# A change to a kernel

A Trainium2 kernel in raw Bass. Each change is traced through the code before it is run; then its result is given, and at the end why.

## The inputs

From the reference program:

~~~python
kernel_name = 'mk_early_fusion_embed_d2_tok_img768_r4_f64e65'
~~~

The reference program's inputs, by name, type and shape:

~~~text
x: float32 [8, 2, 128, 128]
x_txt: int32 [8, 128]
mask_BS_i2_0: int32 [8, 128]
L0_tok_proj_w: float32 [192, 512]
L0_tok_proj_b: float32 [192]
L0_tok_pos_emb: float32 [1, 64, 192]
L0_txt_token_table: float32 [8000, 192]
L0_txt_segm_table: float32 [3, 192]
L0_attn_W_biv: float32 [192, 192]
L0_attn_b_biv: float32 [192]
L0_attn_W_decay: float32 [1, 192]
L0_attn_b_decay: float32 [1]
L0_attn_W_in: float32 [192, 192]
L0_attn_b_in: float32 [192]
L0_ffn_router_w: float32 [192, 8]
L0_ffn_router_b: float32 [8]
L0_ffn_w1: float32 [8, 192, 288]
L0_ffn_b1: float32 [8, 288]
L0_ffn_w2: float32 [8, 288, 192]
L0_ffn_b2: float32 [8, 192]
L1_attn_qkv_w: float32 [576, 192]
L1_attn_proj_w: float32 [192, 192]
L1_attn_proj_b: float32 [192]
L1_ffn_ln_gamma: float32 [192]
L1_ffn_ln_beta: float32 [192]
L1_ffn_router_w: float32 [192, 8]
L1_ffn_w1: float32 [8, 192, 768]
L1_ffn_w2: float32 [8, 768, 192]
~~~

## The kernel

This version passes the check below. Parts that the changes do not touch are left out, as marked.

~~~python
from contextlib import ExitStack
import numpy as np
import concourse.bass as bass
from concourse import mybir
F32 = mybir.dt.float32
BF16 = mybir.dt.bfloat16
I32 = mybir.dt.int32
U32 = mybir.dt.uint32
ALU = mybir.AluOpType
ACT = mybir.ActivationFunctionType
AX = mybir.AxisListType.X
P = 128
B, NPATCH, NTXT, D = 8, 64, 128, 192
T = NPATCH + NTXT
NTOK = B * T
# ... lines 16 to 18 left out
NK = D // KC
# ... lines 20 to 22 left out
NCH = 4
NE = 8
TOPK = 2
NA = TOPK * NJ
# ... lines 27 to 33 stand in the diff
TCH = 64
NCHUNK = T // TCH
PBLK = (8,) * 7
PAIRS = sum(PBLK)
PAIR0 = T - 2 * PAIRS
RING = 4
NV = 2
C1 = 3.140625
C2 = np.pi - C1
MAGIC = 1.5 * 2.0 ** 23
C_ID, C_TRI, C_ONE, C_IOTA, C_MASK = 0, P, 2 * P, 3 * P, 4 * P
# ... lines 45 to 56 left out
def build(nc, x, out):
    ctx = ExitStack()
    with ctx:
        def sb(name, shape, dt=F32):
            return ctx.enter_context(nc.sbuf_tensor(name, shape, dt))
        def sem(name):
            return ctx.enter_context(nc.semaphore(name))
        class Chain:
            def __init__(self, eng, s):
                self.eng, self.sem, self.n = eng, s, 0
            def __call__(self, ins):
# ... lines 68 to 74 stand in the diff
        ident = con[:, C_ID:C_ID + P]
        iota = con[:, C_IOTA:C_IOTA + P]
        sinpos = sb("sinpos", [P, D])
        bp = sb("bp", [P, 2, D])
        h = sb("h", [P, NJ, D])
        xn = sb("xn", [P, NJ, D])
# ... lines 81 to 97 left out
        gb = sb("gb", [KC, 3, NK])
        sd2 = sb("sd2", [P, 2, NJ])
        rs2 = sb("rs2", [P, 2, NJ])
        nm2 = sb("nm2", [P, 2, NJ])
# ... lines 102 to 108 stand in the diff
        ix = sb("ix", [P, NJ, 8], U32)
        ex = sb("ex", [P, NJ, NE + 2])
        idxf = sb("idxf", [P, NJ, 2])
        oh = sb("oh", [P, 2, NJ, NE])
        msk = sb("msk", [P, 2, NE, NJ])
        gate = sb("gate", [P, 2, NJ])
        gate2 = sb("gate2", [P, NJ, TOPK])
# ... lines 116 to 127 left out
        gs = sb("gs", [P, 32])
# ... lines 129 to 131 left out
        xTs = sb("xTs", [P, 2, NK, P])
# ... lines 133 to 135 left out
        def carve(reg, n):
            nonlocal o
            o += n
            return reg[:, o - n:o]
        mraw = carve(reg1, T * NCH * 12)
        Mt = mraw.rearrange("p (t a r c) -> p t a r c", a=NCH, r=3, c=4)
        Mf = mraw.rearrange("p (t a e) -> p e a t", a=NCH, e=12)
        hist = carve(reg1, (T + 1) * NCH * 4).rearrange("p (t a c) -> p t a c", a=NCH, c=4)
        biv = carve(reg1, 3 * NCH * T).rearrange("p (c a t) -> p c a t", c=3, a=NCH)
        dec = carve(reg1, NCH * T).rearrange("p (a t) -> p a t", a=NCH)
        U = NCH * TCH
        def unit(v, n):
            return v.rearrange("p (c a t) -> p c a t", c=n, a=NCH)
        class Buffers:
            def __init__(self, front, back):
                at = 0
                def take(v, n):
                    nonlocal at
                    at += n * U
                    return unit(v[:, at - n * U:at], n)
# ... lines 156 to 160 left out
        prod = carve(reg1, NCH * 12)
        negI = carve(reg1, P)
        LW = P + 2 * NE
        idw = carve(reg1, 3 * LW).rearrange("p (c w) -> p c w", c=3)
        basew = carve(reg1, NCH * 3 * 2 * NE).rearrange("p (t c w) -> p t c w", t=NCH, c=3)
        ODD = (0, 8, 24, 41)
        NODD = ODD[-1]
        podd = carve(reg1, 17 * 48).rearrange("p (i a r c) -> p i a r c", a=NCH, r=3, c=4)
# ... lines 169 to 175 stand in the diff
            return v[:, first * 48:(first + n) * 48].rearrange("p (i a r c) -> p i a r c", a=NCH, r=3, c=4)
        term = [[of_pairs(reg3, (3 * b + k) * PBLK[0], PBLK[0]) for k in range(3)] for b in range(2)]
        comp = [of_pairs(a1f, sum(PBLK[:b]), n) for b, n in enumerate(PBLK[:6])]
        comp += [of_pairs(setA.v.rearrange("p c a t -> p (c a t)"), 0, PBLK[6])]
        PAIR_BANK = (5, 6, 7, 4, 5, 6, 7)
        dodd = of_pairs(setA.trig.rearrange("p c a t -> p (c a t)"), 0, PAIRS - NODD)
        assert o <= NR1
        o = 0
        w1b = carve(reg1, NE * W1R).rearrange("p (e f) -> p e f", e=NE)
        w2b = carve(reg1, NE * (HID1 // HC1) * D).rearrange("p (e c n) -> p e c n", e=NE, n=D)
        o = 0
        patchT = carve(reg1, 4 * PD).rearrange("p (k t) -> p k t", k=4)
        projT = carve(reg1, 4 * D).rearrange("p (k n) -> p k n", k=4)
        lab = carve(reg1, B * NTXT)[0:NSEG, :].bitcast(I32)
        lab2 = carve(reg1, B * NTXT)[0:NSEG, :].bitcast(I32)
        lab3 = carve(reg1, B * NTXT)[0:NSEG, :].bitcast(I32)
        ohl = carve(reg1, B * NTXT)[0:NSEG, :]
        zero = a1[:, 0, :]
        o = NE * W1R + NE * (HID1 // HC1) * D
        xT3 = carve(reg1, NJ * D).rearrange("p (q n) -> p q n", n=3 * P)
        qkvw = carve(reg1, 3 * WQ).rearrange("p (v n) -> p v n", v=3)
        prn = carve(reg1, NK * D)[0:KC, :].rearrange("p (k n) -> p k n", k=NK)
        assert o <= NR1
        w1r = xT[:, :, :].rearrange("p k t -> p (k t)")[:, 0:2 * W1R].rearrange("p (b f) -> p b f", b=2)
        NR2 = NE * NK * HID0 + NE * (HID0 // HC0) * D
        reg2 = sb("reg2", [P, NR2])
        o = 0
        w1a = carve(reg2, NE * NK * HID0)[0:KC + 1, :].rearrange("p (e k f) -> p e k f", e=NE, k=NK)
        w2a = carve(reg2, NE * (HID0 // HC0) * D)[0:KC + 1, :].rearrange("p (e c n) -> p e c n", e=NE, n=D)
        o = 0
        qT = carve(reg2, NK * NTOK)[0:KC, :].rearrange("p (g t) -> p g t", g=NK)
        kb = carve(reg2, NJ * D).rearrange("p (j n) -> p j n", j=NJ)
        vb = carve(reg2, NJ * NK * KV).rearrange("p (j n) -> p j n", n=KV)
# ... lines 209 to 214 stand in the diff
            "p (a v q) -> p a v q", a=NA, v=NV)
        attT = reg3[0:KC + 1, 0:NK * NTOK].rearrange("p (g t) -> p g t", g=NK)
        att = a1
        o = 0
        hact = carve(reg3, HID1)
        hTs = carve(reg3, HID1)
# ... lines 221 to 227 stand in the diff
        ld_ffn0 = sem("ld_ffn0"); ld_attn = sem("ld_attn"); ld_ffn1 = sem("ld_ffn1"); ld_rt = sem("ld_rt")
        zero_ready = sem("zero_ready"); zero_done = sem("zero_done");
        ids_ready = sem("ids_ready"); ohl_ready = sem("ohl_ready")
# ... lines 231 to 250 left out
        xd_written = sem("xd_written")
# ... lines 252 to 254 left out
        slot_ready = sem("slot_ready"); oneP_ready = sem("oneP_ready"); oneS_ready = sem("oneS_ready")
        inv_mm = sem("inv_mm")
        route_done = sem("route_done"); idx2_ready = sem("idx2_ready")
# ... lines 258 to 264 stand in the diff
        kv_mm = sem("kv_mm"); k_ev = sem("k_ev"); v_ev = sem("v_ev"); q_mm = sem("q_mm"); q_ev = sem("q_ev")
        bb_ready = sem("bb_ready"); bias_mm = sem("bias_mm"); rwg_ready = sem("rwg_ready")
        st_mm = sem("st_mm"); st_ev = sem("st_ev"); nd_mm = sem("nd_mm"); att_ready = sem("att_ready")
# ... lines 268 to 270 left out
        block = ctx.enter_context(nc.Block())
        NPAIR = NJ // 2
        NBP = B // 2
        SLOTS = 32
        NGRP = T // SLOTS
        ring = [bank[2 + b][:, :].rearrange("p (t a c) -> p t a c", a=NCH, c=4) for b in range(2)]
        def slot(i):
# ... lines 278 to 283 stand in the diff
        UB = [2, 3, 4, 5, 6, 7, 0, 1, 4, 5, 6, 7]
        RECIP_AT = 18
        XT_BASE = {1: 0, 2: NPAIR, 3: NPAIR + 2}
# ... lines 287 to 296 left out
        def ln_cols(n, g):
            if n == 3:
                return slice(*ACC[g])
            if n == 2:
                return slice(GROUPS[2][g][0], GROUPS[2][g][-1] + 1)
            m = len(GROUPS[n][0])
            return slice(m * g, m * g + m)
        def tok_rows(dram, first=0):
            return dram[first:first + NTOK, :].rearrange("(j p) n -> p j n", p=P)
# ... lines 306 to 325 left out
        def turns_of(act, link, c):
            S = sets[c]
            act.wait_ge(th_ready, c + 1)
            link(nc.scalar.activation(S.yy[:, 0], S.th[:, 1], ACT.Identity, bias=con[:, C_MAGIC:C_MAGIC + 1],
                                      scale=float(1.0 / np.pi)))
            link(nc.scalar.activation(S.yy[:, 0], S.yy[:, 0], ACT.Identity, bias=con[:, C_MAGIC + 1:C_MAGIC + 2]))
            nc.scalar.activation(S.nn[:, 0], S.yy[:, 0], ACT.Copy, scale=-C1)
            nc.scalar.activation(S.nn[:, 1], S.yy[:, 0], ACT.Copy, scale=-C2).then_inc(turns_ready, 1)
        def trig_of(act, link, c):
# ... lines 335 to 338 left out
            nc.scalar.activation(S.trig[:, 2], S.trig[:, 1], ACT.Sin, bias=con[:, C_HPI:C_HPI + 1],
# ... lines 340 to 345 left out
        def turns(l, i):
            return l * sum(1 for n in range(NT) if n % RING == i % RING) + i // RING
        def wait_scatters(eng, l):
            for s in range(RING):
                eng.wait_ge(scat[s], 16 * (sum(1 for i in range(NT) if i % RING == s) * (l + 1)))
        def load_acc(eng, p):
            wait_scatters(eng, 0)
            buf = (xn, a1)[p]
            rows = tok_rows(ybuf, p * NTOK)
            for g, ab in enumerate(ACC):
                js = slice(*ab)
                eng.dma_start(buf[:, js, :], rows[:, js, :]).then_inc(acc_ld[g], 16)
        @block.sync
        def _(sp):
            sp.dma_start(projT, x["projT"].rearrange("(k p) n -> p k n", p=P)).then_inc(ld_patch, 16)
            for q in range(2):
                ts = slice(q * PD // 2, (q + 1) * PD // 2)
                sp.dma_start(patchT[:, :, ts], x["patchT"].rearrange("(k p) t -> p k t", p=P)[:, :, ts]
                             ).then_inc(ld_half[q], 16)
            sp.dma_start(con[:, :], x["consts"]).then_inc(ld_con, 16)
# ... lines 366 to 368 left out
            for k in range(NK):
                rows = slice(k * KC, (k + 1) * KC)
# ... lines 371 to 376 left out
            sp.dma_start(gb2[:, :, :], x["gb2"]).then_inc(ld_rt, 16)
# ... lines 378 to 380 left out
            sp.dma_start(xd[0][NTOK:ROWS, :], zero).then_inc(zero_done, 16)
            sp.dma_start(xd[1][NTOK:ROWS, 0:D], zero).then_inc(zero_done, 16)
            sp.dma_start(xd[1][NTOK:ROWS, D:D2], zero[:, 0:D2 - D]).then_inc(zero_done, 16)
# ... lines 384 to 389 left out
            for g in range(3):
                js = slice(4 * g, 4 * g + 4)
                sp.wait_ge(xn_ready, NJ + 4 * g + 4)
                sp.dma_start(tok_rows(xd[0])[:, js, :], xn[:, js, :]).then_inc(xd_written, 16)
            sp.dma_start(qkvw[:, 0, :], x["qkvT"][0:P, :]).then_inc(ld_attn, 16)
            sp.dma_start(qkvw[:, 1, :], x["qkvT"][D - P:D, :]).then_inc(ld_attn, 16)
            sp.dma_start(qkvw[0:64, 2, :], x["qkvT"][P:D, :]).then_inc(ld_attn, 16)
            sp.dma_start(qkvw[64:P, 2, :], x["qkvT"][0:64, :]).then_inc(ld_attn, 16)
# ... lines 398 to 413 stand in the diff
            wait_scatters(sp, 1)
        @block.gpsimd
        def _(pool):
# ... lines 417 to 421 left out
            for b in range(B):
                pool.indirect_dma_start(xn[:, NPJ + b, :], None, x["table"],
                                        bass.IndirectOffsetOnAxis(ap=ids2[:, b:b + 1], axis=0)
# ... lines 425 to 491 left out
            def expert_dma(l):
                def gather(i):
                    if i >= RING:
                        pool.wait_ge(tx_ev if l else tx_mm, l * NT + i - RING + 1)
                    pool.indirect_dma_start(xs[:, i % RING, 0:(D, D2)[l]], None, xd[l],
                                            bass.IndirectOffsetOnAxis(ap=idxs[:, i:i + 1], axis=0)
                                            ).then_inc(xs_ready[i % RING], 16)
                def scatter(i):
                    pool.wait_ge(y_ev, l * NT + i + 1)
                    if l == 0:
                        pool.indirect_dma_start(ybuf, bass.IndirectOffsetOnAxis(ap=idx2[:, i:i + 1], axis=0),
                                                ys[:, i % RING, :], None).then_inc(scat[i % RING], 16)
                        return
                    if i:
                        pool.wait_ge(scat[(i - 1) % RING], 16 * (turns(l, i - 1) + 1))
                    pool.indirect_dma_start(out, bass.IndirectOffsetOnAxis(ap=idxs[:, i:i + 1], axis=0),
                                            ys[:, i % RING, :], None, compute_op=ALU.add).then_inc(scat[i % RING], 16)
                pool.wait_ge(xd_written, 16 * (3, 6)[l])
# ... lines 510 to 539 left out
        def _(act):
# ... lines 541 to 550 left out
            def ln_std(n, g):
# ... lines 552 to 557 left out
                nc.scalar.activation(sd2[:, 0, js] if n == 4 else std[:, js], mv[:, js, 1], ACT.Sqrt,
                                     bias=con[:, C_EPS:C_EPS + 1]).then_inc(std_ready, 1)
# ... lines 560 to 600 left out
            def bivectors(g):
                for cc in range(3):
                    u = 4 * g + cc
                    act.wait_ge(proj_mm, u + 1)
                    nc.scalar.activation(biv[64:P, cc, :, NPATCH:T],
                                         bank[UB[u]][0:64, :].rearrange("p (a t) -> p a t", a=NCH),
                                         ACT.Copy).then_inc(ev_biv, 1)
            def xt_evac(q):
                act.wait_ge(xt_psum, q + 1)
                col = 256 * (q % NPAIR)
                nc.scalar.activation(xT[0:KC, :, col:col + 256],
                                     bank[q % 2][0:KC, :].rearrange("p (k t) -> p k t", k=NK),
                                     ACT.Copy).then_inc(xT_ready, 1)
# ... lines 614 to 619 left out
            nc.scalar.activation(negI, ident, ACT.Copy, scale=-1.0).then_inc(neg_ready, 1)
# ... lines 621 to 626 left out
            nc.scalar.activation(setA.rd[:, 0], chunk(dec, 0), ACT.Copy, scale=2.0).then_inc(rd_ready, 1)
# ... lines 628 to 650 left out
            nc.scalar.activation(lgx[:, NPJ:NJ, :], bank[0][:, 0:n].rearrange("p (j e) -> p j e", e=NE), ACT.Copy)
            nc.scalar.activation(rsum[:, :, :], bank[0][:, n:n + 2 * NE].rearrange("p (v e) -> p v e", v=2),
                                 ACT.Copy).then_inc(rsum_ready, 1)
# ... lines 654 to 659 left out
            def keep_diagonal(c):
                act.wait_ge(asm_mm, 4 * (c - 1) + 1)
                nc.scalar.activation(entries(c, slice(0, 6, 5)),
                                     bank[4][:, :].rearrange("p (e a t) -> p e a t", e=2, a=NCH), ACT.Copy)
                nc.scalar.activation(entries(c, slice(10, 11)),
                                     bank[7][:, 0:U].rearrange("p (e a t) -> p e a t", e=1, a=NCH),
                                     ACT.Copy).then_inc(diag_ev, 1)
            def keep_off(c):
                for r, (bk, sl) in enumerate(((5, slice(1, 5, 3)), (6, slice(6, 10, 3)), (4, slice(2, 9, 6)))):
                    act.wait_ge(asm_mm, 4 * (c - 1) + 2 + r)
                    nc.scalar.activation(entries(c, sl), bank[bk][:, :].rearrange("p (e a t) -> p e a t", e=2, a=NCH),
                                         ACT.Copy).then_inc(off_ev, 1)
# ... lines 672 to 674 left out
            def keep_states(g):
                end = SLOTS * (g + 1)
                read = 2 * (end if end <= PAIR0 else PAIR0 + (end - PAIR0) // 2) + (1 if g + 1 < NGRP else 0)
                for half in range(2):
                    act.wait_ge(scan_self[half], read)
                if g + 1 < NGRP:
                    nc.scalar.activation(hist[:, SLOTS * g + 1:end + 1], ring[g % 2], ACT.Copy).then_inc(hist_copied, 1)
                else:
                    act.wait_ge(odd_mult, 1)
                    nc.scalar.activation(hist[:, SLOTS * g + 2:end + 1:2], ring[g % 2][:, 1:SLOTS:2],
                                         ACT.Copy).then_inc(hist_copied, 1)
            def keep_pairs(b):
                act.wait_ge(pair_mm, b + 1)
                nc.scalar.activation(comp[b].rearrange("p i a r c -> p (i a r c)"), bank[PAIR_BANK[b]][:, 0:48 * PBLK[b]],
                                     ACT.Copy).then_inc(pair_ready, 1)
# ... lines 690 to 716 left out
            def route_share(l):
                act.wait_ge(slot_ready, l + 1)
                for half in range(2):
                    a0, a1_ = half * NAACT // 2, (half + 1) * NAACT // 2
# ... lines 721 to 724 left out
                    nc.scalar.activation(oneA[:, a0:a1_, :], oneA[:, a0:a1_, :], ACT.Relu,
                                         bias=con[:, C_ONE:C_ONE + 1], scale=-1.0).then_inc(oneS_ready, 1)
            def experts(l, func, hid):
                def nonlin(i, p):
                    act.wait_ge(g1_mm, l * NT + i + 1)
                    if hid == HID0:
                        nc.scalar.activation(hact[:, 0:hid], bank[2][:, 0:hid], func).then_inc(act_done, 1)
                    else:
                        half = hid // 2
# ... lines 734 to 756 stand in the diff
                                     bank[TB[ch]][:, 0:3 * LW].rearrange("p (c w) -> p c w", c=3)[:, :, 0:P].rearrange(
                                         "p c (a n) -> p a c n", a=2), ACT.Copy).then_inc(h_added, 1)
            ln_std(2, 1)
# ... lines 760 to 765 left out
            def xt3_evac(q):
                act.wait_ge(xt_psum, XT_BASE[3] + q + 1)
                nc.scalar.activation(xT3[:, q, :], bank[q % 2][:, 0:3 * P], ACT.Copy).then_inc(xT_ready, 1)
            def v_evac(g):
                act.wait_ge(kv_mm, 2 * g + 2)
                for a in range(2):
                    ps = bank[4 + a][:, 0:2 * DL].rearrange("p (j n) -> p j n", j=2)
                    c = slice(3 * a, 3 * a + 7, 6) if g == 0 else slice(6 * g - 5 + a, 6 * g - 1 + a, 3)
                    nc.scalar.activation(lgx[:, c, :], ps[:, :, D:DL], ACT.Copy).then_inc(l3_ev, 1)
                    nc.scalar.activation(vb4[:, 4 * g + a:4 * g + 4:2, :, 0:KC],
                                         ps[:, :, 0:D].rearrange("p j (a n) -> p j a n", a=NK),
                                         ACT.Copy).then_inc(v_ev, 1)
# ... lines 778 to 788 left out
            def att_evac(i):
                act.wait_ge(at_mm, i + 1)
                t = NPJ + 2 * i
                nc.scalar.activation(attT[0:KC, :, t * P:(t + 2) * P],
                                     bank[5][0:KC, :].rearrange("p (g t) -> p g t", g=NK), ACT.Copy).then_inc(at_ev, 1)
                nc.scalar.activation(attT[0:KC, :, i * P:(i + 1) * P],
                                     bank[6][0:KC, 0:2 * P].rearrange("p (g t) -> p g t", g=NK),
                                     ACT.Copy).then_inc(at_ev, 1)
# ... lines 797 to 810 left out
            nc.scalar.activation(h[:, i, :], b0[:, 0:D], ACT.Copy)
            link(nc.scalar.activation(h[:, t:t + 2, :], b1[:, 0:2 * DL].rearrange("p (j n) -> p j n", j=2)[:, :, 0:D],
                                      ACT.Copy))
# ... lines 814 to 817 left out
            experts(1, ACT.Silu, HID1)
        @block.vector
        def _(dve):
# ... lines 821 to 823 left out
            V.memset(xTs[KC:KC + 1, :, 1, :], 1.0).then_inc(ones_ready, 1)
# ... lines 825 to 833 left out
            V.tensor_scalar(ohl, lab2, con[0:NSEG, C_PART:C_PART + 1], None, ALU.is_equal).then_inc(ohl_ready, 1)
            dve.wait_ge(ld_pos, 64)
            link(V.tensor_tensor(bp[:, 0, :], bp[:, 0, :], bp[:, 1, :], ALU.add))
            def ln_start(n, g, src, ahead=0):
# ... lines 838 to 941 left out
            def product(t, entries, s, half):
                ch = slice(2 * half, 2 * half + 2)
                if s:
                    dve.wait_ge(scan_self[half], 2 * s)
                V.tensor_tensor(prodv[:, ch], entries[:, ch], slot(t)[:, ch].unsqueeze(2).to_broadcast([P, 2, 3, 4]),
                                ALU.mult).then_inc(scan_self[half], 1)
            def total(t, s, half):
                ch = slice(2 * half, 2 * half + 2)
                dve.wait_ge(scan_self[half], 2 * s + 1)
                V.tensor_reduce(slot(t)[:, ch, 0:3], prodv[:, ch], AX, ALU.add).then_inc(scan_self[half], 1)
# ... lines 952 to 991 left out
            for half in range(2):
                dve.wait_ge(scan_self[half], 2 * (PAIR0 + PAIRS) - 2)
# ... lines 994 to 999 left out
            V.tensor_reduce(hist[:, i0 + 1:T:2, :, 0:3], dodd, AX, ALU.add).then_inc(odd_ready, 1)
# ... lines 1001 to 1008 left out
            def route(l):
# ... lines 1010 to 1051 left out
                V.tensor_tensor_scan(msk[:, 1].rearrange("p e j -> p (e j)"), con[:, C_RST:C_RST + NE * NJ],
# ... lines 1053 to 1059 left out
                if l == 1:
                    link(V.tensor_tensor(sm[:, 0, :], gate[:, 0, :], gate[:, 1, :], ALU.add))
                    link(V.reciprocal(sm[:, 1, :], sm[:, 0, :]))
                    V.tensor_tensor(gate2[:, 0:NPJ, :].rearrange("p i k -> p k i"), gate[:, :, 0:NJ:3],
                                    sm[:, 1:2, 0:NJ:3].to_broadcast([P, 2, NPJ]), ALU.mult)
                    trios = "p k (i v) -> p k i v"
                    V.tensor_tensor(gate2[:, NPJ:NJ, :].rearrange("p (i v) k -> p k i v", v=2),
# ... lines 1067 to 1071 left out
                link(V.tensor_tensor(cmpv, bank[7][:, 192:192 + NE].unsqueeze(2).to_broadcast(b8),
                                     con[:, C_THR:C_THR + NJ].unsqueeze(1).to_broadcast(b8), ALU.is_gt))
                link(V.tensor_reduce(te[:, 0, 1:NE + 1], cmpv, AX, ALU.add))
                link(V.tensor_tensor_scan(te[:, 1, :], con[:, C_ONE:C_ONE + NE + 1], te[:, 0, :], 0.0,
# ... lines 1076 to 1108 left out
                slot_v, pad, fold, row = (rt[:, q, 0:32] for q in range(4))
                link(V.tensor_reduce(slot_v, inv[:, :, 0:2], AX, ALU.add))
                V.tensor_scalar(pad, slot_v, 0.0, con[:, C_PAD:C_PAD + 1], ALU.is_equal, ALU.mult)
                link(V.tensor_scalar(fold, slot_v, float(NTOK + 1), float(-NTOK), ALU.is_ge, ALU.mult))
                link(V.scalar_tensor_tensor(out=row, in0=pad, scalar=-1.0, in1=fold, op0=ALU.add, op1=ALU.add))
                link(V.tensor_tensor(idxs[:, :], slot_v, row, ALU.add))
                if l == 0:
                    dve.sem_inc(route_done, 1)
                    link(V.tensor_scalar(pad, slot_v, 0.0, None, ALU.is_equal))
                    link(V.tensor_tensor(pad, pad, con[:, C_PADQ:C_PADQ + 32], ALU.mult))
# ... lines 1119 to 1121 left out
                    dve.sem_inc(route_done, 1)
                    V.tensor_scalar(sel[:, 1, :], slot_v, float(NTOK + 1), None, ALU.is_ge)
                    link(V.tensor_scalar(sel[:, 0, :], slot_v, float(NTOK + 1), None, ALU.is_lt))
            def experts(l, hid, hc):
# ... lines 1126 to 1143 stand in the diff
                                  w1b.rearrange("p e f -> p (e f)")[:, bass.ds(e * W1R, W1R // 2)]
                                  ).then_inc(w1r_dve, 1)
                def evac_h(i):
                    dve.wait_ge(th_mm, l * NT + i + 1)
                    V.tensor_copy(hTs[0:hc, 0:nhc * P], bank[4][0:hc, 0:nhc * P]).then_inc(th_ev, 1)
                def evac_y(i):
                    s = i % RING
                    dve.wait_ge(g2_mm, l * NT + i + 1)
                    if i >= RING:
                        dve.wait_ge(scat[s], 16 * turns(l, i))
# ... lines 1154 to 1161 stand in the diff
                    if l:
                        copy_w(p, p)
                    evac_x(p, p)
                for i in range(NT):
                    if l == 0:
                        evac_h(i)
                    if i + 2 < NT:
                        evac_x(i + 2, i % 2)
                        if l:
                            copy_w(i + 2, i % 2)
                    evac_y(i)
            route(0)
            V.memset(hTs[KC:KC + 1, 0:3 * P], 1.0)
            experts(0, HID0, HC0)
            V.tensor_scalar(xTs[0:KC, 0, 0, :], con[0:KC, C_ONE:C_ONE + P], gb[:, 1, 0:1], None, ALU.mult)
            V.tensor_scalar(xTs[0:KC, 0, 1, :], con[0:KC, C_ONE:C_ONE + P], gb[:, 1, 1:2], None, ALU.mult)
            for k in range(NK):
                V.tensor_scalar(xTs[0:KC, 1, k, :], con[0:KC, C_ONE:C_ONE + P], gb[:, 2, k:k + 1], None, ALU.mult)
# ... lines 1180 to 1185 left out
            V.tensor_copy(colb[:, :], con[:, C_TOK1:C_TOK1 + NA])
# ... lines 1187 to 1190 left out
            for g, ab in enumerate(ACC):
                dve.wait_ge(acc_ld[g], 16 * 2)
                for k, y in ((0, xn), (1, a1)):
# ... lines 1194 to 1212 left out
            def state(i):
# ... lines 1214 to 1216 left out
                for a in range(2):
                    ins = V.tensor_tensor(kvm[:, i % 2, 2 * a:2 * a + 2],
                                          bank[a][0:KC, 0:2 * KV].rearrange("p (g n) -> p g n", g=NK),
                                          con[0:KC, C_MASK:C_MASK + KV].unsqueeze(1).to_broadcast([KC, NK, KV]),
                                          ALU.mult)
                ins.then_inc(st_ev, 1)
            def ratio(i):
# ... lines 1224 to 1232 left out
                for lo, n, ps, dst in ((0, 2, pat, att[:, i:i + 1, :]), (2, 4, txt, att[:, t:t + 2, :])):
                    V.tensor_tensor(dst.rearrange("p j (a n e) -> p (j a) n e", n=hg, e=HD),
# ... lines 1235 to 1328 left out
            experts(1, HID1, HC1)
        @block.tensor
        def _(pe):
            MM = nc.tensor.matmul
            def keep_busy(n, bk):
                for _ in range(n):
                    MM(bank[bk][:, :], con[:, 0:P // 2].bitcast(BF16), con[:, 0:2 * P].bitcast(BF16), start=True, stop=True)
            def rows(k, biased=True):
                return KC + 1 if (k == NK - 1 and biased) else KC
# ... lines 1338 to 1355 left out
            def t_pair(n, q):
                m = XT_BASE[n]
                src, cols = xn, (2 * q, 2 * q + 1)
                if n == 2:
                    src = h
# ... lines 1361 to 1365 left out
                if n == 3:
                    two = xn[:, 2 * q:2 * q + 2, :].rearrange("p j n -> p (j n)")
                    for v in range(3):
                        ins = nc.tensor.transpose(bank[q % 2][:, v * P:(v + 1) * P], two[:, v * P:(v + 1) * P], ident)
                    ins.then_inc(xt_psum, 1)
                    return
                for k in range(NK):
                    for jj in range(2):
                        ins = nc.tensor.transpose(bank[q % 2][0:KC, (2 * k + jj) * P:(2 * k + jj + 1) * P],
                                                  src[:, cols[jj], k * KC:(k + 1) * KC], ident)
# ... lines 1376 to 1384 left out
            def ranks(l):
# ... lines 1386 to 1388 left out
                MM(bank[7][:, 96:192], con[:, C_TRI:C_TRI + P], tile_c, start=True, stop=False)
                MM(bank[7][:, 96:192], con[:, C_ONE:C_ONE + P], upto_c, start=False, stop=True)
                MM(bank[7][:, 192:192 + NE], con[:, C_ONE:C_ONE + P], msk[:, 1, :, NJ - 1],
                   start=True, stop=True).then_inc(rank_mm, 1)
                half = NAACT // 2
                order = [*range(NAACT, NAP[l]), *range(half), *range(NAP[l], NA), *range(half, NAACT)]
                keep_busy((16, 14)[l], 2)
                pe.wait_ge(oneB_ready, l + 1)
                for n, a in enumerate(order):
                    if a < NAACT:
                        pe.wait_ge(oneS_ready, 2 * l + a // half + 1)
# ... lines 1400 to 1404 left out
                             oneB[:, a, 0:NV, :].rearrange("p v q -> p (v q)"),
                             start=(n == 0), stop=(n == NA - 1))
                ins.then_inc(inv_mm, 1)
# ... lines 1408 to 1415 stand in the diff
                    s = i % RING
                    pe.wait_ge(xs_ready[s], 16 * (turns(l, i) + 1))
                    if l == 0:
                        for k in range(NK):
# ... lines 1420 to 1427 stand in the diff
                    if l == 0:
                        for k in range(NK):
                            r = rows(k, biased)
                            ins = MM(bank[2][:, 0:hid], xTs[0:r, p, k, :],
                                     w1v[0:r, bass.ds(e * (NK * hid) + k * hid, hid)],
                                     start=(k == 0), stop=(k == NK - 1))
                        ins.then_inc(g1_mm, 1)
# ... lines 1435 to 1450 stand in the diff
                    for c in range(nhc):
                        ins = nc.tensor.transpose(bank[4][0:hc, c * P:(c + 1) * P], hact[:, c * hc:(c + 1) * hc], ident)
                    ins.then_inc(th_mm, 1)
                def g2(i, p, e):
                    if l == 0:
# ... lines 1456 to 1478 stand in the diff
                        t_h(i)
                    if i + 1 < NT:
                        g1(i + 1, (i + 1) % 2, nxt)
                    g2(i, i % 2, e)
                    e = nxt
# ... lines 1484 to 1518 left out
            for k in range(NK):
                MM(bank[0][:, n:n + NE], con[0:KC, C_ONE:C_ONE + P], rw0[0:KC, k, :], start=(k == 0), stop=(k == NK - 1))
# ... lines 1521 to 1523 left out
            def assemble(c):
                S = sets[c]
                def pair_of(bk, n=2):
                    return bank[bk][:, 0:n * U].rearrange("p (e a t) -> p e a t", e=n, a=NCH)
# ... lines 1528 to 1532 left out
                for bk, n in ((4, 2), (7, 1)):
                    MM(pair_of(bk, n), negI, dec2(c, n), start=True, stop=False)
                    MM(pair_of(bk, n), ident, S.cs[:, 0:1].to_broadcast([P, n, NCH, TCH]), start=False, stop=False)
                pe.wait_ge(sqv_ready, c)
                MM(pair_of(4), ident, S.sq[:, 0:2], start=False, stop=True)
                MM(pair_of(7, 1), ident, S.sq[:, 2:3], start=False, stop=True).then_inc(asm_mm, 1)
                pe.wait_ge(vv_ready, c)
                for r, (bk, minus) in enumerate(((5, 0), (6, 0), (4, 1))):
                    if r == 2:
                        pe.wait_ge(diag_ev, c)
                    MM(pair_of(bk), ident, S.vv[:, r:r + 1].to_broadcast([P, 2, NCH, TCH]), start=True, stop=False)
# ... lines 1544 to 1546 left out
                    for e in range(2):
                        ins = MM(pair_of(bk)[:, e], negI if e == minus else ident, S.qk[:, s], start=False, stop=(e == 1))
                    ins.then_inc(asm_mm, 1)
            def patches_back():
                pe.wait_ge(hist_copied, NPATCH // SLOTS)
                for q in range(2):
                    for c in range(3):
                        for a in range(2):
                            ins = MM(bank[q][NPATCH * a:NPATCH * (a + 1), c * P:(c + 1) * P],
                                     hist[:, 1:NPATCH + 1, 2 * q + a, c], ident, start=True, stop=True)
# ... lines 1557 to 1614 left out
            def kv_mms(g):
# ... lines 1616 to 1626 left out
                def halves(r, w):
                    for a in range(2):
                        rs = slice(64 * a, 64 * a + 64)
# ... lines 1630 to 1641 left out
            def q_mms(g):
# ... lines 1643 to 1646 left out
                def half(m):
# ... lines 1648 to 1652 left out
                for m in range(2):
                    for a in range(2):
                        rs = slice(64 * a, 64 * a + 64)
# ... lines 1656 to 1756 left out
            experts(1, HID1, HC1, w1b, w2b, False)
def constants():
    c = np.zeros((P, NCONST), np.float32)
    p = np.arange(P)
    c[:, C_ID:C_ID + P] = np.eye(P)
    c[:, C_TRI:C_TRI + P] = (p[:, None] < p[None, :]).astype(np.float32) - 1.0
    c[:, C_ONE:C_ONE + P] = 1.0
    e = np.arange(KC)
    c[:KC, C_MASK:C_MASK + KC] = e[:, None] // HD == e[None, :] // HD
    c[:KC, C_MASK + KC:C_MASK + KV] = e[:, None] // HD == np.arange(KC // HD)[None, :]
    c[:, C_IOTA:C_IOTA + P] = p[None, :]
    c[:, C_THR:C_THR + NJ] = P * np.arange(NJ)[None, :]
    c[:, C_RST:C_RST + NE * NJ] = (np.arange(NE * NJ) % NJ != 0)[None, :]
    c[:, C_TOK:C_TOK + NA] = P * np.arange(NA)[None, :]
    c[:, C_PAD] = NTOK + 1 + p
    c[:, C_PADQ:C_PADQ + 32] = TOPK * NTOK + 1 + P * np.arange(32)[None, :] + p[:, None]
    c[:, C_EPS] = EPS
    c[:, C_HPI] = np.pi / 2
# ... lines 1775 to 1778 left out
    order = np.array([j for i in range(B // 2) for j in (i, NPJ + 2 * i, NPJ + 2 * i + 1)])
    c[:, C_TOK1:C_TOK1 + NA] = P * np.concatenate([order, NJ + order])[None, :]
    pos = np.arange(NTXT, dtype=np.float32)[:, None]
    i = np.arange(D, dtype=np.float32)[None, :]
    angle = pos / np.power(np.float32(10000.0), (np.floor(i / np.float32(2.0)) * np.float32(2.0) / np.float32(D)))
    sinpos = np.where(np.arange(D) % 2 == 0, np.sin(angle), np.cos(angle)).astype(np.float32)
    return c, sinpos
def kernel(**inp):
    import concourse.bacc as bacc
    from concourse.bass_utils import run_bass_kernel_spmd
    a = {k: np.asarray(v) for k, v in inp.items()}
    con, sinpos = constants()
    arr = {"consts": con, "sinpos": sinpos}
    n = 128 // 16
    patches = a["x"].reshape(B, 2, n, 16, n, 16).transpose(0, 1, 2, 4, 3, 5).reshape(B * NPATCH, PD).T
    arr["patchT"] = patches
    arr["projT"] = a["L0_tok_proj_w"].T
    arr["projb"] = a["L0_tok_proj_b"].reshape(D)
    arr["pos"] = a["L0_tok_pos_emb"].reshape(NPATCH, D)
    arr["labels"] = a["mask_BS_i2_0"].reshape(B * NTXT)
    arr["ids"] = a["x_txt"].T
    arr["table"] = a["L0_txt_token_table"]
    arr["segm"] = a["L0_txt_segm_table"]
    wb = a["L0_attn_W_biv"].reshape(NB, 3, D).transpose(2, 1, 0)
    wi = a["L0_attn_W_in"].reshape(NB, 3, D).transpose(2, 1, 0)
    wd = np.repeat(a["L0_attn_W_decay"].T, P, axis=1).reshape(D, 1, P)
    arr["wst"] = np.concatenate([np.concatenate([wb, wi], axis=2), wd], axis=1)
    bb = a["L0_attn_b_biv"].reshape(NB, 3).T
    bi = a["L0_attn_b_in"].reshape(NB, 3).T
    bd = np.repeat(a["L0_attn_b_decay"], P).reshape(1, P)
    arr["wst_b"] = np.concatenate([np.concatenate([bb, bi], axis=1), bd], axis=0)[None]
    arr["rw0"], arr["rb0"] = a["L0_ffn_router_w"], a["L0_ffn_router_b"].reshape(1, NE)
    idw = np.zeros((P, 3, P + 2 * NE), np.float32)
    idw[:, :, 0:P] = np.eye(P)[:, None, :]
    rw = a["L0_ffn_router_w"].reshape(NB, 3, NE)
    idw[0:NB, :, P:P + NE] = rw
    idw[NB:P, :, P + NE:] = rw
    arr["idw"] = idw.reshape(P, -1)
    arr["w1a"], arr["b1a"] = a["L0_ffn_w1"], a["L0_ffn_b1"]
    arr["w2a"], arr["b2a"] = a["L0_ffn_w2"], a["L0_ffn_b2"]
    arr["qkvT"] = np.concatenate([a["L1_attn_qkv_w"].T, a["L1_ffn_router_w"], a["L1_ffn_ln_gamma"].reshape(D, 1)], axis=1)
    arr["prT"], arr["prN"] = a["L1_attn_proj_w"].T, a["L1_attn_proj_w"]
    arr["prb"] = a["L1_attn_proj_b"].reshape(1, D)
# ... lines 1822 to 1828 stand in the diff
    nc = bacc.Bacc("TRN2", target_bir_lowering=False, num_devices=1)
    arrays, aps = {}, {}
    for k, v in arr.items():
        v = np.ascontiguousarray(v)
# ... lines 1833 to 1837 left out
    rows = r.results[0]["out"][0:NTOK].reshape(NJ, P, D)
    patches = rows[0:NPJ].reshape(B, NPATCH, D)
    return np.concatenate([patches, rows[NPJ:NJ]], axis=1)
~~~

## The check

Each version is built for the chip and then run in the instruction-level simulator with its race detector on. The run must end, and the outputs must be finite and agree with the reference within bounds. A version can fail by a data race, a semaphore race, a deadlock, NaN or inf, wrong values, a read of memory that it has not written, or a refusal by the build. The simulator fills memory that was never written with NaN and refuses most reads of bytes that still belong to an earlier tile. The race detector takes semaphore waits and drains, with what follows from them, as order. Queue order serves between TensorE's matmuls and transposes, except in the row-tile case below; on another engine it does not order a compute instruction's write after an earlier compute instruction's read, whatever the distance. It also counts as data races, when nothing orders them, two engines on one PSUM bank and 32-partition quadrant, reads included; two matmuls from different row tiles of one tiling mode into one bank and quadrant; and two Pool instructions in which different Q7 cores both read or both write the same 16 partitions, the cores being counted from each operand's start partition. A wait on an engine's compute instruction covers its earlier compute instructions. Most reads of SBUF or PSUM bytes last written under another tensor's name are refused, padding included.

## Change 1, to the kernel above

~~~diff
--- before.py
+++ after.py
@@ -27,7 +27,9 @@
 NT = NTOK * TOPK // P + NE - 1
 HID0, HID1 = 288, 768
 HC0, HC1 = 96, 128
-W1R = HID1 + HID1 // 2
+NK3 = D // 64
+HALF1 = HID1 // 2
+W1R = NK3 * HALF1
 NH, HD = 12, 16
 ROWS = NTOK + P
 EPS = 1e-5
@@ -68,7 +70,8 @@
                 self.n += 1
                 ins.then_inc(self.sem, 1)
                 self.eng.wait_ge(self.sem, self.n)
-        D2 = 2 * P + TOPK
+        DX = D + 64
+        D2 = DX + TOPK
         xd = [nc.dram_tensor(f"xn_rows{l}", [ROWS, w], F32, kind="Internal").ap() for l, w in enumerate((D, D2))]
         ybuf = nc.dram_tensor("expert_rows", [TOPK * NTOK + 32 * P, D], F32, kind="Internal").ap()
         con = sb("con", [P, NCONST])
@@ -102,7 +105,7 @@
         onep = sb("onep", [P, NJ])
         lgx = sb("lgx", [P, NJ, NE])
         base = sb("base", [P, NJ, NE])
-        gb2 = sb("gb2", [P, 2, 2])
+        gb2 = sb("gb2", [P, 2, NK3])
         prw = sb("prw", [KC + 1, NK, DL])
         lgs = sb("lgs", [P, NJ, NE])
         mx = sb("mx", [P, NJ, 8])
@@ -169,7 +172,7 @@
         a1f = a1[:, :, :].rearrange("p j n -> p (j n)")
         setA = Buffers(carve(reg1, 13 * U), carve(reg1, 9 * U))
         assert o <= NR1
-        reg3 = sb("reg3", [P, 2 * HID1 + RING * (D + D2)])
+        reg3 = sb("reg3", [P, max(2 * HID1 + RING * (D + D2), 13 * U)])
         setB = Buffers(reg3[:, 0:13 * U], a1f[:, 0:9 * U])
         sets = (setA, setB, setA)
         def of_pairs(v, first, n):
@@ -209,6 +212,11 @@
         vb4 = vb.rearrange("p (j a) n -> p j a n", a=NK)
         kvm = carve(reg2, 2 * 4 * KV)[0:KC, :].rearrange("p (i a n) -> p i a n", i=2, a=4)
         assert o <= NR2
+        o = 0
+        xT64 = carve(reg2, 2 * NK3 * P).rearrange("p (b k t) -> p b k t", b=2, k=NK3)
+        W2R = HID1 // HC1 * D
+        w2r = carve(reg2, 2 * W2R).rearrange("p (b f) -> p b f", b=2)
+        assert o <= NR2
         oneA = reg3[:, 0:NA * P // 2].bitcast(BF16).rearrange("p (a r) -> p a r", a=NA)
         oneT = reg3[:, NA * P // 2:NA * (P + 32) // 2].bitcast(BF16).rearrange("p (a q) -> p a q", a=NA)
         oneB = a1[:, :, :].rearrange("p j n -> p (j n)")[:, 0:NA * NV * 16].bitcast(BF16).rearrange(
@@ -221,7 +229,9 @@
         hT2 = reg3[:, 0:2 * HID1].rearrange("p (b f) -> p b f", b=2)
         xs = carve(reg3, RING * D2).rearrange("p (s n) -> p s n", s=RING)
         ys = carve(reg3, RING * D).rearrange("p (s n) -> p s n", s=RING)
-        bank = [ctx.enter_context(nc.psum_tensor(f"bank{i}", [P, 512], F32)) for i in range(8)]
+        psum = ctx.enter_context(nc.psum_tensor("bank", [P, 8 * 512], F32))
+        bank = [psum[:, 512 * i:512 * (i + 1)] for i in range(8)]
+        two_banks = [psum[:, 1024 * i:1024 * (i + 1)].rearrange("p (s c) -> p s c", s=2) for i in range(4)]
         ld_con = sem("ld_con"); ld_lab = sem("ld_lab"); ld_ids = sem("ld_ids"); ld_seg = sem("ld_seg")
         ld_patch = sem("ld_patch"); ld_half = [sem(f"ld_half{q}") for q in range(2)]
         ld_pos = sem("ld_pos"); ld_wst = sem("ld_wst")
@@ -258,7 +268,7 @@
         xs_ready = [sem(f"xs_ready{s}") for s in range(RING)]
         scat = [sem(f"scat{s}") for s in range(RING)]
         tx_mm = sem("tx_mm"); tx_ev = sem("tx_ev"); g1_mm = sem("g1_mm"); act_done = sem("act_done")
-        w1r_act = sem("w1r_act"); w1r_dve = sem("w1r_dve")
+        w1r_act = sem("w1r_act"); w2r_act = sem("w2r_act"); w1r_dve = sem("w1r_dve")
         th_mm = sem("th_mm"); th_ev = sem("th_ev"); g2_mm = sem("g2_mm"); y_ev = sem("y_ev")
         acc_ld = [sem(f"acc_ld{g}") for g in range(4)]
         att_ones = sem("att_ones"); base1_ready = sem("base1_ready"); pr_read = sem("pr_read")
@@ -278,6 +288,7 @@
             g, s = divmod((i - 1) % (2 * SLOTS), SLOTS)
             return ring[g][:, s]
         LG_BANK = 6
+        X_BANKS = (0, 2)
         TB = (0, 1, 4, 5)
         PR_BANK = [(4, 7), (4, 7), (4, 7), (0, 1)]
         NAACT, NAP = 10, (13, 12)
@@ -398,16 +409,17 @@
             sp.dma_start(prn, x["prN"].rearrange("(k p) n -> p k n", p=KC)).then_inc(ld_attn, 16)
             load_acc(sp, 0)
             for e in range(NE):
-                sp.dma_start(w1b[:, e, 0:HID1], x["w1b"][e][0:P, :]).then_inc(ld_ffn1, 16)
-                for a in range(2):
-                    fs = slice(a * HID1 // 2, (a + 1) * HID1 // 2)
-                    sp.dma_start(w1b[64 * a:64 * a + 64, e, HID1:W1R], x["w1b"][e][P:D, fs]).then_inc(ld_ffn1, 16)
+                part = w1b[:, e, :].rearrange("p (k f) -> p k f", k=NK3)
+                src = x["w1b"][e].rearrange("(k p) f -> p k f", p=64)
+                sp.dma_start(part[0:64], src[:, :, 0:HALF1]).then_inc(ld_ffn1, 16)
+                sp.dma_start(part[64:P, 0:2], src[:, 1:3, HALF1:HID1]).then_inc(ld_ffn1, 16)
+                sp.dma_start(part[64:P, 2:3], src[:, 0:1, HALF1:HID1]).then_inc(ld_ffn1, 16)
                 sp.dma_start(w2b[:, e, :, :], x["w2b"][e].rearrange("(c p) n -> p c n", p=HC1)).then_inc(ld_ffn1, 16)
             sp.wait_ge(xn5_ready, NJ)
             sp.dma_start(tok_rows(xd[1][:, 0:D]), xn[:, :, :]).then_inc(xd_written, 16)
-            sp.dma_start(tok_rows(xd[1][:, D:2 * P]), xn[:, :, P:D]).then_inc(xd_written, 16)
+            sp.dma_start(tok_rows(xd[1][:, D:DX]), xn[:, :, 0:DX - D]).then_inc(xd_written, 16)
             sp.wait_ge(gate_ready, 1)
-            sp.dma_start(tok_rows(xd[1][:, 2 * P:D2]), gate2[:, :, :]).then_inc(xd_written, 16)
+            sp.dma_start(tok_rows(xd[1][:, DX:D2]), gate2[:, :, :]).then_inc(xd_written, 16)
             sp.wait_ge(res_done, NBP)
             sp.dma_start(tok_rows(out), h[:, :, :]).then_inc(stored, 16)
             sp.wait_ge(stored, 16)
@@ -734,23 +746,35 @@
                         nc.scalar.activation(hT2[:, p, 0:half], bank[2 + 2 * p][:, 0:half], func)
                         nc.scalar.activation(hT2[:, p, half:hid], bank[3 + 2 * p][:, 0:half],
                                              func).then_inc(act_done, 1)
-                def copy_w(i, p):
+                def copy_w1(i, p):
                     e = act.value_load(et[0:1, i:i + 1], min_val=0, max_val=NE - 1)
                     nc.scalar.activation(w1r[:, p, W1R // 2:W1R],
                                          w1b.rearrange("p e f -> p (e f)")[:, bass.ds(e * W1R + W1R // 2, W1R // 2)],
                                          ACT.Copy).then_inc(w1r_act, 1)
+                    return e
+                def copy_w2(i, p, e):
+                    if i >= 2:
+                        act.wait_ge(g2_mm, l * NT + i - 1)
+                    nc.scalar.activation(w2r[:, p, :],
+                                         w2b.rearrange("p e c n -> p (e c n)")[:, bass.ds(e * W2R, W2R)],
+                                         ACT.Copy).then_inc(w2r_act, 1)
                 nc.scalar.activation(scr[:, :], con[:, C_ONE:C_ONE + 1], func)
                 act.wait_ge(route_done, l + 1)
                 if l:
                     act.wait_ge(ld_ffn1, 16 * 4 * NE)
-                    copy_w(0, 0)
-                    copy_w(1, 1)
+                    e0 = copy_w1(0, 0)
+                    e1 = copy_w1(1, 1)
+                    copy_w2(0, 0, e0)
                 nonlin(0, 0)
+                if l:
+                    copy_w2(1, 1, e1)
                 for i in range(NT):
                     if l and i + 2 < NT:
-                        copy_w(i + 2, i % 2)
+                        e = copy_w1(i + 2, i % 2)
                     if i + 1 < NT:
                         nonlin(i + 1, (i + 1) % 2)
+                    if l and i + 2 < NT:
+                        copy_w2(i + 2, i % 2, e)
             for ch in range(NCH):
                 act.wait_ge(back_mm, 3 + ch)
                 nc.scalar.activation(h[:, NPJ + ch:NPJ + ch + 5:4, :].rearrange("p a (n c) -> p a c n", c=3),
@@ -1126,18 +1150,20 @@
                 nhc = hid // hc
                 def evac_x(i, p):
                     dve.wait_ge(tx_mm, l * NT + i + 1)
-                    src = bank[p][:, 0:2 * P].rearrange("p (k t) -> p k t", k=NK)
                     if l == 0:
+                        src = bank[p][:, 0:2 * P].rearrange("p (k t) -> p k t", k=NK)
                         V.tensor_copy(xTs[0:KC, p, :, :], src[0:KC]).then_inc(tx_ev, 1)
                     else:
-                        dst = xTs[:, p, :, :]
-                        row = xs[:, i % RING, 2 * P:D2]
+                        dst = xT64[:, p, :, :].rearrange("p k (s t) -> p k s t", s=2)
+                        src = two_banks[X_BANKS[i == 1]]
+                        row = xs[:, i % RING, DX:D2]
                         link(V.tensor_tensor(gs[:, i:i + 1], row[:, 0:1], sel[:, 0, i:i + 1], ALU.mult))
                         V.scalar_tensor_tensor(out=gs[:, i:i + 1], in0=row[:, 1:2], scalar=sel[:, 1, i:i + 1],
                                                in1=gs[:, i:i + 1], op0=ALU.mult, op1=ALU.add)
-                        V.tensor_scalar(dst[:, 0, :], src[:, 0, :], gb2[:, 0, 0:1], gb2[:, 1, 0:1], ALU.mult, ALU.add)
-                        V.tensor_scalar(dst[:, 1, :], src[:, 1, :], gb2[:, 0, 1:2], gb2[:, 1, 1:2],
-                                        ALU.mult, ALU.add).then_inc(tx_ev, 1)
+                        for k in range(NK3):
+                            ins = V.tensor_scalar(dst[:, k], src[:, :, 64 * k:64 * k + 64], gb2[:, 0, k:k + 1],
+                                                  gb2[:, 1, k:k + 1], ALU.mult, ALU.add)
+                        ins.then_inc(tx_ev, 1)
                 def copy_w(i, p):
                     e = dve.value_load(et[0:1, i:i + 1], min_val=0, max_val=NE - 1)
                     V.tensor_copy(w1r[:, p, 0:W1R // 2],
@@ -1154,8 +1180,9 @@
                     if l == 0:
                         V.tensor_copy(ys[:, s, :], bank[6][:, 0:D]).then_inc(y_ev, 1)
                     else:
-                        V.tensor_scalar(ys[:, s, :], bank[6][:, 0:D], gs[:, i:i + 1], None,
-                                        ALU.mult).then_inc(y_ev, 1)
+                        link(V.tensor_scalar(ys[:, s, :], bank[6][:, 0:D], gs[:, i:i + 1], None, ALU.mult))
+                        V.scalar_tensor_tensor(out=ys[:, s, :], in0=bank[7][:, 0:D], scalar=gs[:, i:i + 1],
+                                               in1=ys[:, s, :], op0=ALU.mult, op1=ALU.add).then_inc(y_ev, 1)
                 if l:
                     dve.wait_ge(ld_ffn1, 16 * 4 * NE)
                 for p in range(2):
@@ -1408,8 +1435,9 @@
                 keep_busy(16, 7)
             def experts(l, hid, hc, w1, w2, biased):
                 nhc = hid // hc
-                w1v = w1.rearrange("p e k f -> p (e k f)") if l == 0 else None
-                w2v = w2.rearrange("p e c n -> p (e c n)")
+                if l == 0:
+                    w1v = w1.rearrange("p e k f -> p (e k f)")
+                    w2v = w2.rearrange("p e c n -> p (e c n)")
                 def expert_of(i):
                     return pe.value_load(et[0:1, i:i + 1], min_val=0, max_val=NE - 1)
                 def t_x(i):
@@ -1420,8 +1448,16 @@
                             ins = nc.tensor.transpose(bank[s % 2][0:KC, k * P:(k + 1) * P],
                                                       xs[:, s, k * KC:(k + 1) * KC], ident)
                     else:
-                        nc.tensor.transpose(bank[s % 2][:, 0:P], xs[:, s, 0:P], ident)
-                        ins = nc.tensor.transpose(bank[s % 2][:, P:2 * P], xs[:, s, P:2 * P], ident)
+                        if i >= 2:
+                            pe.wait_ge(tx_ev, NT + (i if i > 2 else 1))
+                        dst = two_banks[X_BANKS[i == 1]]
+                        for k in range(NK3):
+                            for a in range(2):
+                                rs = slice(64 * a, 64 * a + 64)
+                                ins = nc.tensor.transpose(
+                                    dst[:, a, 64 * k:64 * k + 64],
+                                    xs[rs, s, 64 * k:64 * k + P],
+                                    con[rs, C_ID + 64 * a:C_ID + 64 * a + 64])
                     ins.then_inc(tx_mm, 1)
                 def g1(i, p, e):
                     pe.wait_ge(tx_ev, l * NT + i + 1)
@@ -1435,16 +1471,14 @@
                         return
                     pe.wait_ge(w1r_act, i + 1)
                     pe.wait_ge(w1r_dve, i + 1)
-                    half = nhc // 2
-                    def h_of(c):
-                        return bank[2 + 2 * p + c // half][:, (c % half) * P:(c % half + 1) * P]
-                    for c in range(nhc):
-                        MM(h_of(c), w1r[:, p, c * hc:(c + 1) * hc], xTs[:, p, 0, :], start=(c % half == 0), stop=False)
-                    for c in range(half):
-                        for a in range(2):
-                            rs = slice(64 * a, 64 * a + 64)
-                            ins = MM(h_of(c + half * a), w1r[rs, p, HID1 + c * hc:HID1 + (c + 1) * hc],
-                                     xTs[rs, p, 1, :], start=False, stop=(c == half - 1))
+                    for c in range(nhc // 2):
+                        for k in range(NK3):
+                            for a in range(2):
+                                rs = slice(64 * a, 64 * a + 64)
+                                col = k * HALF1 + c * hc
+                                ins = MM(bank[2 + 2 * p + a][:, c * P:(c + 1) * P], w1r[rs, p, col:col + hc],
+                                         xT64[rs, p, k, :], start=(c == 0 and k == 0),
+                                         stop=(c == nhc // 2 - 1 and k == NK3 - 1))
                     ins.then_inc(g1_mm, 1)
                 def t_h(i):
                     pe.wait_ge(act_done, l * NT + i + 1)
@@ -1456,23 +1490,31 @@
                         pe.wait_ge(th_ev, i + 1)
                     else:
                         pe.wait_ge(act_done, NT + i + 1)
+                        pe.wait_ge(w2r_act, i + 1)
                     if l or i:
                         pe.wait_ge(y_ev, l * NT + i)
                     for c in range(nhc):
-                        r = hc + 1 if (c == nhc - 1 and biased) else hc
-                        ins = MM(bank[6][:, 0:D], (hTs if l == 0 else hT2[:, p])[0:r, c * P:(c + 1) * P],
-                                 w2v[0:r, bass.ds(e * (nhc * D) + c * D, D)],
-                                 start=(c == 0), stop=(c == nhc - 1))
+                        if l == 0:
+                            r = hc + 1 if (c == nhc - 1 and biased) else hc
+                            ins = MM(bank[6][:, 0:D], hTs[0:r, c * P:(c + 1) * P],
+                                     w2v[0:r, bass.ds(e * (nhc * D) + c * D, D)],
+                                     start=(c == 0), stop=(c == nhc - 1))
+                            continue
+                        for a in range(2):
+                            rs = slice(64 * a, 64 * a + 64)
+                            ins = MM(bank[6 + a][:, 0:D], hT2[rs, p, c * P:(c + 1) * P],
+                                     w2r[rs, p, c * D:(c + 1) * D],
+                                     start=(c == 0), stop=(c == nhc - 1))
                     ins.then_inc(g2_mm, 1)
                 pe.wait_ge(route_done, l + 1)
                 pe.wait_ge(ones_ready, 1)
                 pe.wait_ge(ld_ffn0 if l == 0 else ld_ffn1, 16 * (2 * NE + 2) if l == 0 else 16 * 4 * NE)
-                e = expert_of(0)
+                e = expert_of(0) if l == 0 else None
                 t_x(0)
                 t_x(1)
                 g1(0, 0, e)
                 for i in range(NT):
-                    nxt = expert_of(i + 1) if i + 1 < NT else None
+                    nxt = expert_of(i + 1) if l == 0 and i + 1 < NT else None
                     if i + 2 < NT:
                         t_x(i + 2)
                     if l == 0:
@@ -1822,7 +1864,7 @@
     g = a["L1_ffn_ln_gamma"].reshape(NK, KC).T
     be = a["L1_ffn_ln_beta"].reshape(NK, KC).T
     arr["gb"] = np.stack([g, be, a["L1_attn_proj_b"].reshape(NK, KC).T], axis=1)
-    arr["gb2"] = np.stack([np.stack([v[0:P], np.concatenate([v[P:D], v[P:D]])], axis=1)
+    arr["gb2"] = np.stack([np.concatenate([v.reshape(NK3, 64).T, np.roll(v.reshape(NK3, 64), -1, axis=0).T], axis=0)
                            for v in (a["L1_ffn_ln_gamma"], a["L1_ffn_ln_beta"])], axis=1)
     arr["rw1"] = a["L1_ffn_router_w"]
     arr["w1b"], arr["w2b"] = a["L1_ffn_w1"], a["L1_ffn_w2"]
~~~

### Trace

1. The hunks, in order.
   - `W1R = NK3 * HALF1`, with NK3 = 3 and HALF1 = 384.
   - `DX = D + 64` and `D2 = DX + TOPK`.
   - `gb2` becomes [P, 2, 3].
   - The size of `reg3` becomes a `max`.
   - New views `xT64` and `w2r` in `reg2`.
   - One PSUM tensor `psum`, with `bank` and `two_banks` as views.
   - New semaphore `w2r_act`; `X_BANKS = (0, 2)`.
   - SP loads of `w1b` and stores to `xd[1]`.
   - ACT `copy_w1` and `copy_w2`.
   - DVE `evac_x` and `evac_y`.
   - PE `t_x`, `g1`, `g2` and `expert_of` for layer 1.
   - Host array `gb2`.

2. Sizes. Old W1R was 768 + 384 = 1152; new is 3·384 = 1152, so `w1r`, `w1b` and the later carve offsets stay. DX = 256 and D2 = 258, as before. `reg3`: 2·768 + 4·(192 + 258) = 3336 against 13·256 = 3328, so it stays 3336. `xT64` takes 768 columns and `w2r` takes 2·1152 = 2304, together 3072, under NR2 = 9216. `psum` is 4096 fp32 = 16 KiB per partition, the whole of PSUM, as eight banks were.

3. Do `xT64` and `w2r` overwrite something live? Columns 0 to 3071 are exactly `qT` (NK·NTOK = 3072). `qT` is the attention query, and layer 1 routing follows attention. ACT writes `w2r` after `act.wait_ge(route_done, l + 1)`. DVE raises that after using the result of `ranks(1)`, whose matmuls are later on PE than the attention ones, and a wait covers earlier instructions of that engine. DVE writes `xT64` after `tx_mm`, also later on PE. The name is `reg2` throughout. Both views are written on all 128 partitions before PE reads them, so partitions 96 to 127 hold no stale part.

4. `w1b` loads. `part[0:64]` takes source k = 0, 1, 2 of hidden 0:384. `part[64:P, 0:2]` takes k = 1, 2 of hidden 384:768, and `part[64:P, 2:3]` takes k = 0. The shapes [64,3,384], [64,2,384] and [64,1,384] agree on both sides. With `w2b` there are four DMAs per expert, matching `16 * 4 * NE`. So the upper half needs feature chunk (k+1) mod 3.

5. Does the transposed x supply that? A row of `xd[1]` is 192 features, then features 0:64, then two gates. `xs[rs, s, 64 * k:64 * k + P]` for k = 2 is columns 128:256: chunk 2, then chunk 0. The output partitions 0:64 hold chunk k and 64:128 hold chunk k+1. On the host, `np.roll(..., -1, axis=0).T` puts chunk k+1 in rows 64:128 of `gb2`, so gamma and beta follow. `xd_written` still reaches 48 + 48 = 96, that is 16·6. The zeroed columns D:D2 are still 66 wide.

6. Are the transposes legal? Input [64, 128], identity `con[rs, C_ID + 64 * a:...]` [64, 64], which is the diagonal block, and output [128, 64]. Both operands start at partition 64a. Token half a goes to columns 64k:64k+64 of bank a of the pair. Row tile 0 writes bank 0 or 4 and row tile 1 writes bank 1 or 5. The Trainium skill's PSUM page forbids different row tiles in one bank at once; here each has its own.

7. DVE reads `src[:, :, 64 * k:64 * k + 64]`, [P, 2, 64] with a step of one bank, into `dst[:, k]`, also [P, 2, 64] and in token order. Can one instruction span two banks? The skill's Advanced Engine Details say TRN2 allows reading multiple PSUM banks in one instruction. Both scalars are fp32 [P,1] in SBUF.

8. Reuse of banks 0/1 and 4/5. NT = 24 + 7 = 31. t_x(0) uses 0/1 and t_x(1) uses 4/5. t_x(2) waits `tx_ev` ≥ 32, evac_x(0). t_x(3) waits 34, evac_x(2); t_x(16) waits 47, evac_x(15); t_x(30) waits 61, evac_x(29). Those are the last readers of 0/1. g1(1) writes 4/5 after `tx_ev` ≥ 33, after evac_x(1) has read them.

9. Is t_x(1) early on banks 4/5 against attention readers? PE has waited for `oneS_ready` in `ranks(1)`, which covers ACT work before `route_share(1)`, and for `route_done`, which covers earlier DVE work. The placement of the residual evacuations is in left-out lines, but normalisation and routing need their `h`, so they precede. No printed line contradicts this.

10. g1. For p = 0, a = 0 writes bank 2 and a = 1 bank 3; for p = 1, banks 4 and 5. `start=(c == 0 and k == 0)` clears each bank once; columns of c = 1, 2 then find clear bits and overwrite at k = 0, then accumulate. Bank 2+2p holds hidden 0:384 and 3+2p hidden 384:768, the halves `nonlin` copies to `hT2[:, p, 0:half]` and `half:hid`. g1(2) reuses bank 2 after g2(0) waited `act_done` ≥ 32, so nonlin(0) is finished.

11. Is `xT64[p]` or `w1r[p]` rewritten while g1(i) reads? evac_x(i+2) waits for t_x(i+2), issued on PE after g1(i); DVE `copy_w` follows that evacuation. ACT's `copy_w1(i + 2, i % 2)` follows nonlin(i), which waited for g1(i). Both close.

12. `w2r`. copy_w2(0) and (1) write fresh slots. copy_w2(2) waits `g2_mm` ≥ 31 + 1 = g2(0); copy_w2(30) waits 31 + 29 = g2(28), same slot. g2(i) waits `w2r_act` ≥ i + 1. The content is `w2b` rows of 1152, chunk c at c·192, matching `w2r[rs, p, c * D:...]`; `ld_ffn1` was waited for on ACT.

13. Can these waits form a cycle? At trip i, ACT does copy_w1(i+2), nonlin(i+1), copy_w2(i+2). PE does t_x(i+2), g1(i+1), g2(i). nonlin(i+1) needs g1(i+1), which needs copy_w1(i+1) from a trip earlier. copy_w2(i+2) needs g2(i), which needs copy_w2(i) and evac_y(i−1). t_x(i+2) needs evac_x(i+1), which DVE does in trip i−1 before evac_y(i−1). Every need points backwards. The Pool loop is left out, but its gather wait on `tx_ev` is unchanged and four trips behind.

14. g2 and `evac_y`. Row halves sum in banks 6 and 7 with `start=(c == 0)` each. PE waits `y_ev` ≥ 31 + i before overwriting. The first DVE instruction writes `ys`, with `link` waiting; the second reads bank 7 and `ys`, so only one PSUM tensor input. `gs` comes from evac_x(i), which precedes `tx_ev`, g1, g2 and then `g2_mm`, so it is ordered. `keep_busy(16, 7)` precedes g2 on PE and is covered by the `g1_mm` and `act_done` chain.

15. hT2 slot p is rewritten by nonlin(i+1) after g1(i+1), issued after g2(i−1), its last reader. `xs` is released by `tx_ev`, after PE's transposes and DVE's gate reads.

16. Removed pieces: layer 1 no longer uses `w2v` or a PE expert register. `e` is None and used only under l == 0. The ACT values e0 and e1 stay alive together over a few instructions, as PE's `e` and `nxt` did.

17. The riskiest new accesses are the `w2r` copy over `qT` and t_x reusing the bank pair; `act.wait_ge(route_done, l + 1)` and `pe.wait_ge(tx_ev, NT + (i if i > 2 else 1))` close them. No fault was found; what remains is a builder rule on the views or a left-out use. The forecast is a pass.

Verdict before the run: it passes the check (chance of passing: 84 in 100).

### Result

The version passed the check. It also gave the right result on a Trainium2 chip.

## Why change 1 passed

A near version failed with a data race:

~~~text
PsumBankConflict: PSUM bank conflict (core 0): PE WRITE(bank) and the earlier DVE READ(bank) both use PSUM bank 0, partitions 0-31, and nothing orders them: the earlier instruction is DVE instruction #1111 and engine PE is only synchronized with DVE instructions through #1106.
[cut]
~~~

From that version to this one:

~~~diff
--- before.py
+++ after.py
@@ -1450,5 +1450,5 @@
                     else:
                         if i >= 2:
-                            pe.wait_ge(tx_ev, NT + (i - 1 if i > 2 else 1))
+                            pe.wait_ge(tx_ev, NT + (i if i > 2 else 1))
                         dst = two_banks[X_BANKS[i == 1]]
                         for k in range(NK3):
~~~

The place closest to breaking is the reuse of banks 0 and 1. From `X_BANKS[i == 1]`, every `t_x(i)` except `t_x(1)` writes banks 0 and 1, so from i = 3 the previous reader is `evac_x(i-1)`. In trip i - 2, PE issues `t_x(i)` before `g1(i-1)`, so the `tx_ev` wait in `g1` for that evacuation comes too late to help.

The line that holds is `pe.wait_ge(tx_ev, NT + (i if i > 2 else 1))`. With NT = 31, `t_x(3)` waits for 34, which is `evac_x(2)`; `t_x(2)` needs only 32, `evac_x(0)`, since `evac_x(1)` reads banks 4 and 5.

The near version had `i - 1`. There `t_x(3)` waits for 33, which `g1(1)` had already waited for, and `evac_x(2)` may still be reading bank 0. The message says just this: a PE write and a DVE read of bank 0, with PE synchronised through #1106 and the read at #1111. The pair is likely `t_x(3)` and `evac_x(2)`: that call issues five DVE compute instructions after `evac_x(1)`. The rule is the skill's PSUM page, that two engines may not use one bank and quadrant at once, and the message applies it.

The trace in hindsight. The forecast was right. Step 8 decided it: it gave the waits 32, 34, 47 and 61 with their evacuations, and all recount correctly with NT = 31. Step 9 rested on left-out lines for the earlier readers of banks 4 and 5, and step 3 partly on unprinted routing code. The pass settles both for the check, together with the builder's acceptance of the two-bank views that step 17 left open. The chip run supports the two-bank read of step 7.

To carry over. When a change moves a double-buffered PSUM target onto one bank pair, recount the wait before each write so that it names the last reader of that pair, and check whether a later instruction's wait on the same engine comes too late to help.
